# A change to a kernel

A Trainium2 kernel in raw Bass. Each change is traced through the code before it is run; then its result is given, and at the end why.

## The inputs

From the reference program:

~~~python
kernel_name = 'mk_decoder_postln_d4_seqx_r4_2c54ce'
~~~

The reference program's inputs, by name, type and shape:

~~~text
x: float32 [8, 256, 256]
ctx_1024: float32 [8, 120, 256]
fside_SxS2_0: float32 [256, 120]
mask_BxSxS2_ik1: int32 [8, 256, 120]
mask_BxS2_if0: int32 [8, 120]
L0_attn_Wq: float32 [256, 256]
L0_attn_bq: float32 [256]
L0_attn_Wk: float32 [256, 256]
L0_attn_bk: float32 [256]
L0_attn_Wv: float32 [256, 256]
L0_attn_bv: float32 [256]
L0_attn_Wo: float32 [256, 256]
L0_attn_bo: float32 [256]
L0_xattn_Wq: float32 [256, 256]
L0_xattn_bq: float32 [256]
L0_xattn_Wk: float32 [256, 256]
L0_xattn_bk: float32 [256]
L0_xattn_Wv: float32 [256, 256]
L0_xattn_bv: float32 [256]
L0_ffn_Wg: float32 [256, 8]
L0_ffn_W_in: float32 [8, 256, 1024]
L0_ffn_W_out: float32 [8, 512, 256]
L1_attn_w_lqkv: float32 [128, 384]
L1_attn_b_lqkv: float32 [384]
L1_attn_w_gqkv: float32 [128, 384]
L1_attn_b_gqkv: float32 [384]
L1_attn_w_comp: float32 [1024, 256]
L1_attn_b_comp: float32 [256]
L1_attn_w_lproj: float32 [128, 128]
L1_attn_b_lproj: float32 [128]
L1_attn_w_gproj: float32 [128, 128]
L1_attn_b_gproj: float32 [128]
L1_attn_w_gate: float32 [256, 2]
L1_attn_b_gate: float32 [2]
L1_xattn_WQ: float32 [16, 256, 16]
L1_xattn_WK: float32 [16, 256, 16]
L1_xattn_WV: float32 [16, 256, 16]
L1_xattn_WO: float32 [256, 256]
L1_ffn_weight: float32 [256, 256]
L1_ffn_bias: float32 [256]
L2_attn_proj_w: float32 [256, 768]
L2_attn_proj_b: float32 [768]
L2_attn_filter_time: float32 [2, 1, 512, 256]
L2_xattn_Wq: float32 [256, 256]
L2_xattn_bq: float32 [256]
L2_xattn_Wk: float32 [256, 256]
L2_xattn_bk: float32 [256]
L2_xattn_Wv: float32 [256, 256]
L2_xattn_bv: float32 [256]
L2_xattn_random_weights: float32 [256, 256]
L2_xattn_random_bias: float32 [256]
L2_ffn_router_W: float32 [256, 15]
L2_ffn_router_b: float32 [15]
L2_ffn_sW1: float32 [256, 256]
L2_ffn_sb1: float32 [256]
L2_ffn_sW2: float32 [256, 256]
L2_ffn_sb2: float32 [256]
L2_ffn_eW1: float32 [15, 256, 256]
L2_ffn_eb1: float32 [15, 256]
L2_ffn_eW2: float32 [15, 256, 256]
L2_ffn_eb2: float32 [15, 256]
L3_attn_Wq: float32 [256, 256]
L3_attn_bq: float32 [256]
L3_attn_Wk: float32 [256, 256]
L3_attn_bk: float32 [256]
L3_attn_Wv: float32 [256, 2048]
L3_attn_bv: float32 [2048]
L3_attn_gamma: float32 [256]
L3_attn_beta: float32 [256]
L3_xattn_Wq: float32 [256, 256]
L3_xattn_Wk: float32 [256, 256]
L3_xattn_Wv: float32 [256, 256]
L3_xattn_gq: float32 [16]
L3_xattn_bq: float32 [16]
L3_xattn_gk: float32 [16]
L3_xattn_bk: float32 [16]
L3_xattn_Wp: float32 [256, 256]
L3_xattn_bp: float32 [256]
L3_ffn_wqkv: float32 [2, 256, 1536]
L3_ffn_q_scale: float32 [2, 64]
L3_ffn_k_scale: float32 [2, 64]
L3_ffn_wo: float32 [2, 512, 256]
L3_ffn_ln_g: float32 [2, 256]
L3_ffn_ln_b: float32 [2, 256]
L3_ffn_w1: float32 [2, 256, 1364]
L3_ffn_b1: float32 [2, 1364]
L3_ffn_w2: float32 [2, 682, 256]
L3_ffn_b2: float32 [2, 256]
~~~

## The kernel

This version passes the check below. Parts that the changes do not touch are left out, as marked.

~~~python
from contextlib import ExitStack, contextmanager
import numpy as np
import concourse.bass as bass
from concourse import mybir
F32 = mybir.dt.float32
BF16 = mybir.dt.bfloat16
I32 = mybir.dt.int32
U32 = mybir.dt.uint32
ALU = mybir.AluOpType
ACT = mybir.ActivationFunctionType
AX = mybir.AxisListType
P = 128
B, L, D = 8, 256, 256
LC = 120
T = B * L
TILES = T // P
GROUP = 2 * L
GROUPS = T // GROUP
GT = GROUP // P
# ... lines 20 to 25 left out
def signals_of_even_turns(sem):
    S = Names()
    S.x_copied = S.q_stored = sem("x_copied_or_q_stored")
    S.max_done = S.k_normed = sem("max_done_or_k_normed")
    S.probs_done = S.scalar_step = sem("probs_done_or_scalar_step")
    S.out_done = S.x_in_used = sem("out_done_or_x_in_used")
    S.out_stored = S.q_squared = sem("out_stored_or_q_squared")
    S.y_done = S.gate_stored = sem("y_done_or_gate_stored")
    S.residual_done = S.blank_done = sem("residual_done_or_blank_done")
    S.var_done = sem("var_done")
    S.rstd_done = sem("rstd_done")
    S.xT_done = sem("xT_done")
    S.vector_step = S.mu_done = sem("vector_step_or_mu_done")
    S.pool_step = sem("pool_step")
    S.aux_done = S.v_done = sem("aux_done_or_v_done")
    S.aux_stored = S.probsT_done = sem("aux_stored_or_probsT_done")
    S.hid_done = S.slots_loaded_0 = sem("hid_done_or_slots_loaded_0")
    S.hid_stored = S.slots_loaded_1 = sem("hid_stored_or_slots_loaded_1")
    S.x_normed = sem("x_normed")
    S.xT_stored = sem("xT_stored")
    S.stats_done = sem("stats_done")
    S.mean_done = sem("mean_done")
    S.y_added = S.gelu_done = sem("y_added_or_gelu_done")
    S.table_done = S.slots_loaded_2 = S.last_copied = sem("table_done_or_slots_loaded_2_or_last_copied")
    S.slot_done = S.k_stored = sem("slot_done_or_k_stored")
    S.hot_done = S.v_stored = sem("hot_done_or_v_stored")
    S.share_done = S.scores_done = sem("share_done_or_scores_done")
    S.shareT_done = S.oT_done = sem("shareT_done_or_oT_done")
    S.shareT_stored = S.oT_stored = sem("shareT_stored_or_oT_stored")
    S.row_turned = S.outT_stored = sem("row_turned_or_outT_stored")
    S.row_stored = S.out_turned = sem("row_stored_or_out_turned")
    S.inner_done = S.pair0_stored = sem("inner_done_or_pair0_stored")
    S.inner_stored = S.pair1_stored = sem("inner_stored_or_pair1_stored")
    S.back_summed = S.side_added = sem("back_summed_or_side_added")
    S.mid_stored = S.q_done = sem("mid_stored_or_q_done")
    S.mid_turned = S.k_done = sem("mid_turned_or_k_done")
    S.back_loaded_0 = S.sums_done = sem("back_loaded_0_or_sums_done")
    S.back_loaded_1 = S.k_squared = sem("back_loaded_1_or_k_squared")
    S.back_loaded_2 = S.q_summed = sem("back_loaded_2_or_q_summed")
    S.back_loaded_3 = S.k_summed = sem("back_loaded_3_or_k_summed")
    S.row_loaded_0 = S.rq_done = sem("row_loaded_0_or_rq_done")
    S.row_loaded_1 = S.rk_done = sem("row_loaded_1_or_rk_done")
    S.row_loaded_2 = S.q_rotated = sem("row_loaded_2_or_q_rotated")
    S.row_loaded_3 = S.gate_done = sem("row_loaded_3_or_gate_done")
    S.row_loaded_4 = S.xc_stored = sem("row_loaded_4_or_xc_stored")
    S.row_loaded_5 = S.sq_stored = sem("row_loaded_5_or_sq_stored")
    S.row_loaded_6 = S.spread_done = sem("row_loaded_6_or_spread_done")
    S.row_loaded_7 = S.root_done = sem("row_loaded_7_or_root_done")
    S.bias_loaded_0 = S.inverse_done = sem("bias_loaded_0_or_inverse_done")
    S.bias_loaded_1 = S.xc_scaled = sem("bias_loaded_1_or_xc_scaled")
    S.bias_loaded_2 = S.xn_stored = sem("bias_loaded_2_or_xn_stored")
    S.bias_loaded_3 = S.bias_added = sem("bias_loaded_3_or_bias_added")
    S.bias_loaded_4 = sem("bias_loaded_4")
    S.bias_loaded_5 = sem("bias_loaded_5")
    return S, [S.x_copied, S.bias_loaded_5], 52
def signals_of_odd_turns(sem):
    S = Names()
    S.qk_done = S.oT_stored = sem("odd_qk_done_or_oT_stored")
    S.q_stored = S.gk_done = sem("odd_q_stored_or_gk_done")
    S.k_stored = sem("odd_k_stored")
    S.v_done = sem("odd_v_done")
    S.v_stored = sem("odd_v_stored")
    S.scores_done = sem("odd_scores_done")
    S.max_done = S.gk_stored = sem("odd_max_done_or_gk_stored")
    S.probs_done = sem("odd_probs_done")
    S.probsT_done = sem("odd_probsT_done")
    S.probsT_stored = S.hid_done = sem("odd_probsT_stored_or_hid_done")
    S.out_done = sem("odd_out_done")
    S.y_done = sem("odd_y_done")
    S.residual_done = sem("odd_residual_done")
    S.var_done = S.k_normed = sem("odd_var_done_or_k_normed")
    S.rstd_done = S.q_squared = sem("odd_rstd_done_or_q_squared")
    S.xT_done = sem("odd_xT_done")
    S.vector_step = sem("odd_vector_step")
    S.scalar_step = S.back0_stored = sem("odd_scalar_step_or_back0_stored")
    S.pool_step = S.gv_done = sem("odd_pool_step_or_gv_done")
    S.aux_done = S.oT_done = sem("odd_aux_done_or_oT_done")
    S.aux_stored = S.gv_stored = sem("odd_aux_stored_or_gv_stored")
    S.hid_stored = S.back1_stored = sem("odd_hid_stored_or_back1_stored")
    S.x_normed = S.k_squared = sem("odd_x_normed_or_k_squared")
    S.side_added = sem("odd_side_added")
    S.xT_stored = sem("odd_xT_stored")
    S.q_done = S.cg_done = sem("odd_q_done_or_cg_done")
    S.k_done = S.cg_stored = sem("odd_k_done_or_cg_stored")
    S.q_rotated = S.pre_stats = sem("odd_q_rotated_or_pre_stats")
    S.q_turned = S.pre_mean = sem("odd_q_turned_or_pre_mean")
    S.stats_done = S.q_summed = sem("odd_stats_done_or_q_summed")
    S.mean_done = S.k_summed = sem("odd_mean_done_or_k_summed")
    S.y_added = S.rq_done = sem("odd_y_added_or_rq_done")
    S.sums_done = S.rk_done = sem("odd_sums_done_or_rk_done")
    S.spread_done = S.k_straight = sem("odd_spread_done_or_k_straight")
    S.root_done = S.k_turned = sem("odd_root_done_or_k_turned")
    S.inverse_done = sem("odd_inverse_done")
    S.xc_scaled = sem("odd_xc_scaled")
    S.xn_stored = sem("odd_xn_stored")
    S.gelu_done = sem("odd_gelu_done")
    S.bias_added = sem("odd_bias_added")
    S.k_rounded = sem("odd_k_rounded")
    S.gate_stored = sem("odd_gate_stored")
# ... lines 125 to 131 left out
    S.back_loaded_1 = S.outT_stored = sem("odd_back_loaded_1_or_outT_stored")
    S.back_loaded_2 = S.out_turned = sem("odd_back_loaded_2_or_out_turned")
    S.back_loaded_3 = S.pair0_stored = sem("odd_back_loaded_3_or_pair0_stored")
    S.slots_loaded_0 = S.pair1_stored = sem("odd_slots_loaded_0_or_pair1_stored")
    S.slots_loaded_1 = S.mu_done = sem("odd_slots_loaded_1_or_mu_done")
# ... lines 137 to 143 stand in the diff
    S.row_loaded_6 = sem("odd_row_loaded_6")
    S.row_loaded_7 = sem("odd_row_loaded_7")
    S.bias_loaded_0 = sem("odd_bias_loaded_0")
    S.bias_loaded_1 = sem("odd_bias_loaded_1")
    S.bias_loaded_2 = sem("odd_bias_loaded_2")
# ... lines 149 to 232 left out
def signals_of_convolution(S):
# ... lines 234 to 243 left out
    N.residual_done = S.bias_loaded_2
# ... lines 245 to 253 left out
def signals_of_features(S):
    N = Names()
    N.aux_done = S.row_loaded_3
    N.aux_stored = S.row_loaded_2
# ... lines 258 to 272 left out
    N.residual_done = S.back_loaded_1
# ... lines 274 to 285 left out
    N.x_normed = S.gate_stored
# ... lines 287 to 290 left out
def run_three(nc, K, programs):
    def interleave(parts):
        at, left = 0, list(parts)
# ... lines 294 to 347 left out
def signals_after_linear(S):
# ... lines 349 to 353 left out
    N.k_stored = S.gate_stored
# ... lines 355 to 361 left out
    N.residual_done = S.xc_scaled
# ... lines 363 to 387 left out
def spread(ap, n):
    return ap.unsqueeze(2).broadcast_to([ap.shape[0], ap.shape[1], n])
# ... lines 390 to 399 left out
def tail_vector(nc, v, K, t, g, y=None, residual=None, whole=None, before=0, round=0, bank=0):
# ... lines 401 to 403 left out
    for p in range(GT // 2):
        if residual:
            residual(p)
        elif not whole:
            add_x(nc, v, K, t, g, y, p, round)
        v.wait_ge(S.residual_done, GT * round + 2 * p + 2)
        pair_statistics(nc, v, K, t, p, before)
    normalise_tiles(nc, v, K, t, g, round, bank)
def add_x(nc, v, K, t, g, y, p, round=0):
    v.wait_ge(K.S.y_done, GT * round + 2 * p + 2)
    nc.vector.tensor_tensor(t.r[:, 2 * p:2 * p + 2, :], y(p), K.x_tok[:, bass.ds(g * GT + 2 * p, 2), :], ALU.add
                            ).then_inc(K.S.residual_done, 2)
# ... lines 416 to 453 left out
def run_late(nc, K, t, body, bank, make_r=None, load=lambda sp, g: None):
# ... lines 455 to 457 left out
    with nc.Fori(0, GROUPS - 1) as g:
        body(g + 1, late_tail(nc, K, t, g, bank, make_r, load))
    last = late_tail(nc, K, t, GROUPS - 1, bank, make_r, load)
# ... lines 461 to 495 left out
def tail_scalar(nc, a, K, t, g, before=0, round=0, bank=0):
    for p in range(GT // 2):
        a.wait_ge(K.S.norm_done, before + 2 * GT + 2 * p + 2)
        nc.scalar.copy(K.x_tok[:, bass.ds(g * GT + 2 * p, 2), :], t.xn[:, 2 * p:2 * p + 2, :]
# ... lines 500 to 562 left out
def softmax_scalar(nc, a, K, C, b, outT):
    S = K.S
    for u in range(C.units + LAG + 1 + 1):
        if u < C.units:
# ... lines 567 to 570 left out
            for n, (c, w, total) in enumerate(C.rows(u)):
                ins = nc.scalar.activation(b.probs[:, u % LAG, c:c + w], scores[:, c:c + w], ACT.Exp,
                                           bias=b.neg_max[:, u % (LAG + 1), n:n + 1], accum_out=total)
# ... lines 574 to 619 left out
def normalise_group(nc, v, K, n, turned, sums, den, out, steps):
# ... lines 621 to 624 left out
    nc.vector.tensor_tensor(out, turned, den.unsqueeze(3).broadcast_to(list(turned.shape)), ALU.mult
                            ).then_inc(S.out_stored, 1)
def normalise(nc, v, K, sums, out, den, steps):
# ... lines 628 to 631 left out
    return nc.vector.tensor_tensor(out, sums[:, :, 0:hd], spread(den, hd), ALU.mult)
# ... lines 633 to 636 left out
def batch_statistics(nc, v, K, t, b):
    S, n = K.S, b % 2
    v.wait_ge(S.residual_done, b + 1)
    for i in range(2):
        ins = nc.vector.bn_stats(t.stats[:, n, i, :], K.x_tok[:, 2 * b + i, :])
# ... lines 642 to 648 left out
def batch_power(nc, p, K, t, b):
    n = b % 2
    p.wait_ge(K.S.var_done, b + 1)
    nc.gpsimd.tensor_tensor(t.rstd[:, n, :], t.rstd[:, n, :], K.minus_half[:, 0:2], ALU.pow).then_inc(K.S.rstd_done, 1)
def batch_normalise(nc, v, K, t, b):
    v.wait_ge(K.S.rstd_done, b + 1)
    for i in range(2):
        x = K.x_tok[:, 2 * b + i, :]
        ins = nc.vector.tensor_scalar(x, x, t.mv[:, b % 2, i, 0:1], t.rstd[:, b % 2, i:i + 1], ALU.subtract, ALU.mult)
    ins.then_inc(K.S.x_normed, 1)
def batch_turn(nc, pe, K, b, bank):
    pe.wait_ge(K.S.x_normed, b + 1)
    for k in range(KT):
        for i in range(2):
            ins = nc.tensor.transpose(K.bank[bank][:, (2 * k + i) * P:(2 * k + i + 1) * P],
                                      K.x_tok[:, 2 * b + i, k * P:(k + 1) * P], K.ident[:])
# ... lines 665 to 669 left out
def at_step(t, every, count):
    return t // every if t >= 0 and t % every == 0 and t // every < count else None
def heads_out(nc, K, A, weight, X, Z, least=None, heads_of=lambda n: slice(4 * n, 4 * n + 4)):
# ... lines 673 to 718 left out
    def normalise(v, u):
# ... lines 720 to 733 left out
        nc.vector.tensor_tensor(o[:, b % 2, :, heads_of(n), :], turned[:, :, :, 0:HD],
                                inverse[:, u % 2, :, :].unsqueeze(3).broadcast_to([P, 2, 4, HD]), ALU.mult
                                ).then_inc(S.out_stored, 1)
    def residual(v, b):
        x2 = K.x_tok[:, 2 * b:2 * b + 2, :]
        v.wait_ge(S.y_done, b + 1)
        nc.vector.tensor_tensor(x2, x2, K.bank[Z][:, :].rearrange("p (i d) -> p i d", i=2), ALU.add
                                ).then_inc(S.residual_done, 1)
        batch_statistics(nc, v, K, tail, b)
    def finish(v, b):
        batch_normalise(nc, v, K, tail, b)
    def power(p, b):
        batch_power(nc, p, K, tail, b)
    c.out_rows, c.free, c.turn_out, c.turn_o, c.output, c.turn_x = out_rows, free, turn_out, turn_o, output, turn_x
    c.store_out, c.store_oT, c.store_x, c.normalise, c.residual, c.finish, c.power = (
        store_out, store_oT, store_x, normalise, residual, finish, power)
    return c
def linear_attention(nc, K):
# ... lines 752 to 768 left out
    def sync(sp):
        follow_weights(sp, K, 0)
        fill = K.rows_in[0:40 * P, :].rearrange("(n p) c -> p n c", p=P)
        for k in range(KT):
            sp.dma_start(fill[:, :, k * P:(k + 1) * P], K.ident[:].unsqueeze(1).broadcast_to([P, 40, P])
                         ).then_inc(K.rows_cleared, 16)
        sp.dma_start(fill[:, :, D:D + 2], K.blank[:].unsqueeze(1).broadcast_to([P, 40, 2])
                     ).then_inc(K.rows_cleared, 16)
        sp.wait_ge(S.zeros_done, 1)
        sp.dma_start(K.rows_back[0:2 * T, :].rearrange("(n p) d -> p n d", p=P),
                     zeros.unsqueeze(1).broadcast_to([P, 2 * TILES, D])).then_inc(K.back_cleared, 16)
        sp.wait_ge(K.back_cleared, 16)
        yield
    def gpsimd(p):
# ... lines 783 to 799 left out
        for t in range(STEPS):
# ... lines 801 to 804 left out
            if (b := at_step(t, QUADS, B)) is not None:
                x2 = K.x_tok[:, 2 * b:2 * b + 2, :]
                nc.gpsimd.tensor_tensor(x2, x2, W["bo"].broadcast_to([P, 2, D]), ALU.add).then_inc(S.y_added, 1)
# ... lines 808 to 915 left out
    def vector(v):
# ... lines 917 to 941 left out
        for t in range(STEPS):
# ... lines 943 to 948 left out
            if (b := at_step(t - BACK - 4, QUADS, B)) is not None:
                v.wait_ge(S.y_added, b + 1)
                c.residual(v, b)
# ... lines 952 to 979 left out
def add_output_bias(nc, v, K, g, bias, y, t, late, gates=0):
    S = K.S
    late.used(v)
    for i in range(GT // 2):
        x2 = K.x_tok[:, bass.ds(g * GT + 2 * i, 2), :]
        nc.vector.tensor_tensor(t.r[:, 2 * i:2 * i + 2, :], x2, bias.broadcast_to([P, 2, D]), ALU.add
                                ).then_inc(S.gate_done, 1)
    def residual(i):
        v.wait_ge(S.y_done, 2 * i + 2)
        v.wait_ge(S.gate_done, gates + i + 1)
        nc.vector.tensor_tensor(t.r[:, 2 * i:2 * i + 2, :], y(i).rearrange("p (i d) -> p i d", i=2),
                                t.r[:, 2 * i:2 * i + 2, :], ALU.add).then_inc(S.residual_done, 2)
    for i in range(GT // 2):
        residual(i)
def one_head(nc, K, A, W, scores_from, ready=lambda pe, b: None):
# ... lines 995 to 1030 left out
    def products(pe, b):
        pe.wait_ge(S.probsT_stored, b + 1)
        pe.wait_ge(S.v_stored, b + 1)
        if b:
            pe.wait_ge(S.residual_done, b)
# ... lines 1036 to 1065 left out
    def store_probs(v, b):
# ... lines 1067 to 1071 left out
        if b >= 2:
            v.wait_ge(S.residual_done, b - 1)
        nc.vector.reciprocal(c.inverse[:, b % 2, :], c.den[:, b % 2, :]).then_inc(S.sums_done, 1)
    def residual(v, b):
        v.wait_ge(S.y_done, b + 1)
        v.wait_ge(S.sums_done, b + 1)
        for i in range(2):
            x = K.x_tok[:, 2 * b + i, :]
            ins = nc.vector.scalar_tensor_tensor(out=x, in0=K.bank[c.Y][:, i * D:(i + 1) * D],
                                                 scalar=c.inverse[:, b % 2, i:i + 1], in1=x, op0=ALU.mult, op1=ALU.add)
        ins.then_inc(S.residual_done, 1)
        batch_statistics(nc, v, K, c.tail, b)
# ... lines 1084 to 1087 left out
    c.exps, c.store_x, c.store_values, c.maxima, c.store_probs, c.residual, c.normalise = (
        exps, store_x, store_values, maxima, store_probs, residual, normalise)
    return c
def cross_attention(nc, K, first, earlier):
# ... lines 1092 to 1099 left out
    def sync(sp):
        sp.dma_start(mask, K.mask.rearrange("(i p) k -> p i k", p=P)).then_inc(K.mask_loaded, 16)
        sp.wait_ge(earlier.residual_done, B)
        follow_weights(sp, K, 1)
        yield
    def gpsimd(p):
        p.wait_ge(K.mask_loaded, 16)
        yield
        for t in range(STEPS):
            if (b := at_step(t - 2, 1, B)) is not None:
                batch_power(nc, p, K, c.tail, b)
# ... lines 1111 to 1173 left out
    def vector(v):
# ... lines 1175 to 1194 left out
        for t in range(STEPS):
# ... lines 1196 to 1207 left out
            if (b := at_step(t - 2, 1, B)) is not None:
                c.residual(v, b)
# ... lines 1210 to 1222 left out
def mixture_top2(nc, K):
# ... lines 1224 to 1236 left out
    top, total = A(TILES), A(TILES)
# ... lines 1238 to 1259 left out
    with turn(nc, K) as block:
# ... lines 1261 to 1281 left out
        def _(p):
# ... lines 1283 to 1312 left out
            for b in range(B):
                batch_power(nc, p, K, tail, b)
        @block.tensor
        def _(pe):
# ... lines 1317 to 1348 left out
            def sum_back(b):
                pe.wait_ge(back_loaded[b % 4], 16 * (b // 4 + 1))
                if b >= 4:
                    pe.wait_ge(S.residual_done, b - 3)
# ... lines 1353 to 1356 left out
            pe.wait_ge(S.gate_stored, 1)
            for g in range(GROUPS):
# ... lines 1359 to 1390 left out
        def _(a):
# ... lines 1392 to 1404 left out
            nc.scalar.copy(sheets[:, 0, :, 0:D], K.x_tok[:]).then_inc(S.x_copied, 1)
            a.wait_ge(S.max_done, 1)
            nc.scalar.activation(prob, prob, ACT.Exp).then_inc(S.probs_done, 1)
            nc.scalar.copy(sheets[:, 1, :, 0:D], K.x_tok[:]).then_inc(S.x_copied, 1)
# ... lines 1409 to 1418 left out
        def _(v):
# ... lines 1420 to 1422 left out
            nc.vector.tensor_copy(padded[:, :, 0:E], W["wg"]).then_inc(S.gate_stored, 1)
# ... lines 1424 to 1426 left out
            logits = K.bank[1][:, :].rearrange("p (j g e) -> p g j e", j=GT, g=GROUPS)[:, :, :, 0:E]
            by_group = lambda x: x.rearrange("p (g j) e -> p g j e", g=GROUPS)
            then(nc.vector.tensor_reduce(top.rearrange("p (g j) -> p g j", g=GROUPS), logits, AX.X, ALU.max))
            nc.vector.tensor_tensor(by_group(prob), logits,
                                    top.rearrange("p (g j) -> p g j", g=GROUPS).unsqueeze(3).broadcast_to(
                                        [P, GROUPS, GT, E]), ALU.subtract).then_inc(S.max_done, 1)
            v.wait_ge(S.probs_done, 1)
            then(nc.vector.tensor_reduce(total, prob, AX.X, ALU.add))
            then(nc.vector.reciprocal(total, total))
            then(nc.vector.tensor_tensor(prob, prob, spread(total, E), ALU.mult))
# ... lines 1437 to 1444 left out
            for c in range(TOP):
                ins = nc.vector.tensor_tensor(hot[:, c, :, :], experts.unsqueeze(1).broadcast_to([P, TILES, E]),
# ... lines 1447 to 1464 left out
            then(nc.vector.tensor_tensor(total, share[:, 0, :], share[:, 1, :], ALU.add))
            then(nc.vector.tensor_scalar(total, total, 1e-9, None, ALU.max))
            then(nc.vector.reciprocal(total, total))
            for c in range(TOP):
                ins = nc.vector.tensor_tensor(sheets[:, c, :, D:D + 1], share[:, c, :].unsqueeze(2), total.unsqueeze(2),
# ... lines 1470 to 1491 left out
            def add_back(b):
                x2 = K.x_tok[:, 2 * b:2 * b + 2, :]
                v.wait_ge(S.back_summed, b + 1)
                nc.vector.tensor_tensor(x2, x2, K.bank[b % 4][:, :].rearrange("p (i d) -> p i d", i=2), ALU.add
                                        ).then_inc(S.residual_done, 1)
# ... lines 1497 to 1520 left out
            nc.gpsimd.affine_select(out=m[:, 0:P // 2], in_=m[:, 0:P // 2], compare_op=ALU.is_gt, fill=MASKED,
                                    base=P // 2, pattern=[[0, P // 2]], channel_multiplier=-1)
def local_global_attention(nc, K):
    W, S, A = weights_of(K, 3), K.S, Arena(K)
# ... lines 1525 to 1531 stand in the diff
    vh, gvh = A(2, 2, H, 32), A(H, 32)
    probs, probsT = A(3, 2, 3 * P), A(2, 2, 3 * P)
    low, outT, o, den = A(2, 2, 2), A(2, L), A(2, 2, P), A(2, 2, 4)
    oT, ogT = A(2, L), A(P, 4)
    both, junk = A(2, 2, D), A(D)
    logit, top, gate, total = A(GT, 2), A(GT), A(GT, 2), A(GT)
    hide, parity, qk_bias = A(4 * P), A(2), A(6)
    tail = tail_buffers2(A)
    def batch_of_unit(u):
        g, r = divmod(u, SPAN)
# ... lines 1542 to 1549 left out
    def units_through(b):
        return SPAN * (b // 2) + 4 * (b % 2) + 4
    def locals_in(e):
        return e - e // 3
    with turn(nc, K) as block:
        @block.sync
        def _(sp):
            follow_weights(sp, K, 3)
            fill = K.rows_in.rearrange("(n p) c -> p n c", p=P)
            for k in range(KT):
                sp.dma_start(fill[:, :, k * P:(k + 1) * P], K.ident[:].unsqueeze(1).broadcast_to([P, 62, P])
                             ).then_inc(K.rows_cleared, 16)
            sp.dma_start(fill[:, :, D:D + 2], K.blank[:].unsqueeze(1).broadcast_to([P, 62, 2])
                         ).then_inc(K.rows_cleared, 16)
        @block.gpsimd
        def _(p):
# ... lines 1566 to 1571 left out
            for at in (0, 2 * P, 3 * P):
                ins = nc.gpsimd.affine_select(out=hide[:, at:at + P], in_=hide[:, at:at + P], compare_op=ALU.is_ge,
                                              fill=-MASKED, base=0, pattern=[[-1, P]], channel_multiplier=1)
            ins.then_inc(S.masks_done, 1)
            p.wait_ge(S.masks_done, 4)
# ... lines 1577 to 1584 stand in the diff
                if b == 0:
                    weights_are_in(pe, K, 3)
                x = K.x_feat[:, 0, b * L:(b + 1) * L]
                if b % 2 == 0 and b:
                    pe.wait_ge(S.gk_stored, b // 2)
# ... lines 1590 to 1620 left out
            def scores(u):
                b = batch_of_unit(u)
                if b is None:
                    pe.wait_ge(S.gk_stored, u // SPAN + 1)
# ... lines 1625 to 1651 left out
            def products(u):
# ... lines 1653 to 1655 left out
                if b is None:
                    pe.wait_ge(S.gv_stored, u // SPAN + 1)
# ... lines 1658 to 1691 left out
            def output(b):
# ... lines 1693 to 1697 left out
                elif g < GROUPS - 1:
# ... lines 1699 to 1707 left out
            def turn_x(b):
                pe.wait_ge(S.cg_stored, min(b // 2 + 2, GROUPS))
# ... lines 1710 to 1712 left out
            for t in range(STEPS):
                if (n := at_step(t - LEAD - 5, 2, QUADS)) is not None:
                    turn_out(n)
                for i in range(2):
                    if (g := at_step(t - 4 * i, SPAN, GROUPS)) is not None:
# ... lines 1718 to 1720 left out
                if (e := at_step(t - LEAD - 8, 4, EVENTS)) is not None:
                    turn_back(e)
                if (g := at_step(t - 8, SPAN, GROUPS)) is not None:
                    project_global(g)
# ... lines 1725 to 1731 stand in the diff
                        project_v(2 * g + i)
                for i in range(2):
                    if (g := at_step(t - 22 - i, SPAN, GROUPS)) is not None:
                        output(2 * g + i)
# ... lines 1736 to 1740 left out
        def _(a):
# ... lines 1742 to 1760 left out
            def store_global(g):
                a.wait_ge(S.gk_done, g + 1)
                if g:
                    a.wait_ge(S.scores_done, SPAN * g)
# ... lines 1765 to 1788 left out
            def store_back(e):
# ... lines 1790 to 1794 left out
                if r == 2:
                    nc.scalar.copy(ogT, spread(turned, 4)).then_inc(S.back0_stored, 1)
                else:
                    nc.scalar.copy(oT[:, r, 0:P], turned).then_inc(S.back0_stored, 1)
            def gates(g):
                a.wait_ge(S.gate_done, g + 1)
                if g:
                    a.wait_ge(S.residual_done, 2 * g)
# ... lines 1803 to 1809 stand in the diff
                for i in range(2):
                    if (g := at_step(t - 4 * i, SPAN, GROUPS)) is not None:
                        store_qk(2 * g + i)
                if (n := at_step(t - LEAD - 3, 2, QUADS)) is not None:
                    store_out(n)
                if (u := at_step(t - LEAD - 1, 1, UNITS)) is not None:
                    store_probs(u)
                if (g := at_step(t - 24, SPAN, GROUPS)) is not None:
# ... lines 1818 to 1822 left out
                if (g := at_step(t - 6, SPAN, GROUPS)) is not None:
                    store_compressed(g)
        @block.vector
        def _(v):
# ... lines 1827 to 1846 left out
            def store_gv(g):
                v.wait_ge(S.gv_done, g + 1)
                if g:
                    v.wait_ge(S.out_done, SPAN * g)
# ... lines 1851 to 1871 left out
            def normalise(n):
# ... lines 1873 to 1884 left out
                for i in range(tiles):
                    ins = nc.vector.tensor_tensor(
                        o[:, e % 2, i, half * 64:half * 64 + 64].rearrange("p (h d) -> p h d", h=4),
                        turned[i][:, :, 0:HD], spread(den[:, n % 2, i, :], HD), ALU.mult)
# ... lines 1889 to 1895 left out
            def gate_logits(b):
                g, i = divmod(b, 2)
                v.wait_ge(S.y_done, b + 1)
                if b >= 2:
                    v.wait_ge(S.residual_done, b - 1)
                nc.vector.tensor_tensor(both[:, i, :, :], K.bank[YV][:, :].rearrange("p (i d) -> p i d", i=2),
# ... lines 1902 to 1905 left out
                for n in range(2):
                    for c in range(2):
                        then(nc.vector.tensor_tensor_reduce(junk, both[:, i, n, :], W["wgate"][:, 0, c * D:(c + 1) * D],
                                                            1.0, 0.0, ALU.mult, ALU.add, logit[:, 2 * i + n, c:c + 1]))
            def gate_tops(g):
                then(nc.vector.tensor_tensor(logit, logit, W["bgate"].broadcast_to([P, GT, 2]), ALU.add))
                then(nc.vector.tensor_reduce(top, logit, AX.X, ALU.max))
                nc.vector.tensor_tensor(logit, logit, spread(top, 2), ALU.subtract).then_inc(S.gate_done, 1)
            def gate_shares(g):
# ... lines 1915 to 1929 stand in the diff
                for i in range(2):
                    if (g := at_step(t - 22 - i, SPAN, GROUPS)) is not None:
                        gate_logits(2 * g + i)
                if (n := at_step(t - LEAD - 5, 2, QUADS)) is not None:
                    normalise(n)
                if (g := at_step(t - 24, SPAN, GROUPS)) is not None:
                    gate_tops(g)
                for i in range(2):
                    if (g := at_step(t - 4 * i - 1, SPAN, GROUPS)) is not None:
                        store_v(2 * g + i)
                if (u := at_step(t - LEAD - 1, 1, UNITS)) is not None:
                    store_probs(u)
                if (e := at_step(t - LEAD - 8, 4, EVENTS)) is not None and e % 3 < 2:
                    store_back(e)
                if (g := at_step(t - 8, SPAN, GROUPS)) is not None:
                    store_gv(g)
# ... lines 1946 to 1956 stand in the diff
    q = Names()
    q.w16 = K.weights[:, at:at + KT * D // 2].bitcast(BF16).rearrange("p (k d) -> p k d", k=KT)
    small = K.weights[:, at + KT * D // 2:at + KT * D // 2 + 32]
    q.peak, q.peaks, q.most, q.scale, q.back = small[:, 0:B], small[:, 8:10], small[:, 10:11], small[:, 12:14], small[:, 14:16]
    q.out_scale = small[:, 16:17]
    return q
def side_attention(nc, K):
# ... lines 1964 to 1975 left out
    with turn(nc, K) as block:
# ... lines 1977 to 1980 left out
        def _(p):
            def subtract(u):
                p.wait_ge(S.max_done, u + 1)
                rows = probs[:, u % RING, :, :, :, :].rearrange("p r i s k -> p (r i s) k")
                nc.gpsimd.tensor_tensor(rows, rows, neg_max[:, u % RING, :].unsqueeze(2).broadcast_to([P, 8, LC]), ALU.add
# ... lines 1986 to 2101 left out
        def _(v):
# ... lines 2103 to 2118 left out
            def add_side(u):
# ... lines 2120 to 2122 left out
                for r in range(2):
                    ins = nc.vector.tensor_tensor(
                        probs[:, u % RING, r, :, :, :], K.bank[SCORES[r]][:, 0:4 * LC].rearrange("p (i s k) -> p i s k", i=2, s=2),
                        W["side"].unsqueeze(2).broadcast_to([P, 2, 2, LC]), ALU.add)
# ... lines 2127 to 2132 left out
            def peak(b):
                v.wait_ge(S.x_normed, b + 1)
                nc.vector.tensor_reduce(q.peak[:, b:b + 1], K.x_tok[:, 2 * b:2 * b + 2, :].rearrange("p i d -> p (i d)"),
# ... lines 2136 to 2140 left out
            for t in range(STEPS):
# ... lines 2142 to 2147 left out
                if (b := at_step(t - BACK - 4, QUADS, B)) is not None:
                    c.residual(v, b)
# ... lines 2150 to 2166 left out
def quantised_linear(nc, K, later):
# ... lines 2168 to 2182 left out
    def gpsimd(p):
# ... lines 2184 to 2192 left out
        for t in range(STEPS):
            for part in range(PARTS):
                if part == 0 and (b := at_step(t - 1, 1, B)) is not None:
                    rounded(b)
                if part == 1 and (b := at_step(t - 1, 1, B)) is not None:
                    batch_power(nc, p, K, tail, b)
# ... lines 2199 to 2243 left out
    def vector(v):
# ... lines 2245 to 2253 left out
        def residual(b):
            x2 = K.x_tok[:, 2 * b:2 * b + 2, :]
            v.wait_ge(S.y_done, b + 1)
            nc.vector.scalar_tensor_tensor(
                out=y16[:, b % 2, :, :], in0=K.bank[Y][:, :].rearrange("p (i d) -> p i d", i=2),
                scalar=q.out_scale, in1=W["bias"].broadcast_to([P, 2, D]), op0=ALU.mult, op1=ALU.add
                ).then_inc(S.bias_added, 1)
            v.wait_ge(S.bias_added, b + 1)
            nc.vector.tensor_tensor(x2, x2, y16[:, b % 2, :, :], ALU.add).then_inc(S.residual_done, 1)
            batch_statistics(nc, v, K, tail, b)
# ... lines 2264 to 2274 left out
        for t in range(STEPS):
            for part in range(PARTS):
                if part == 2 and (b := at_step(t - 1, 1, B)) is not None:
                    residual(b)
# ... lines 2279 to 2295 left out
def long_convolution(nc, K, first, earlier):
# ... lines 2297 to 2305 left out
    def sync(sp):
        sp.wait_ge(earlier.residual_done, B)
        follow_weights(sp, K, 6)
        yield
    def gpsimd(p):
# ... lines 2311 to 2321 left out
        for t in range(STEPS):
# ... lines 2323 to 2325 left out
            if (b := at_step(t - 1, 1, B)) is not None:
                batch_power(nc, p, K, tail, b)
# ... lines 2328 to 2426 left out
    def vector(v):
        def store_gates(b, e):
            v.wait_ge(S.qk_done, 3 * b + e + 1)
            if b >= 2:
                v.wait_ge((S.scores_done, S.gate_done, S.residual_done)[e], (4 * b - 4, b - 1, b - 1)[e])
# ... lines 2432 to 2447 left out
        def gate(b):
# ... lines 2449 to 2452 left out
        def residual(b):
            x2, y = K.x_tok[:, 2 * b:2 * b + 2, :], gates[:, b % 2, 2, :]
            v.wait_ge(S.out_done, 2 * b + 2)
            v.wait_ge(S.q_stored, 3 * b + 3)
            nc.vector.tensor_tensor(y, K.bank[BACK[1]][:, :], y, ALU.mult).then_inc(S.y_added, 1)
            v.wait_ge(S.y_added, b + 1)
            nc.vector.tensor_tensor(x2, x2, y.rearrange("p (i d) -> p i d", i=2), ALU.add
                                    ).then_inc(S.residual_done, 1)
            batch_statistics(nc, v, K, tail, b)
# ... lines 2462 to 2466 left out
        for t in range(STEPS):
# ... lines 2468 to 2474 left out
            if (b := at_step(t - 1, 1, B)) is not None:
                residual(b)
            yield
            if (b := at_step(t, 1, B)) is not None:
                gate(b)
# ... lines 2480 to 2495 left out
def random_feature_attention(nc, K, first, earlier):
# ... lines 2497 to 2504 left out
    def sync(sp):
        sp.wait_ge(earlier.residual_done, B)
        follow_weights(sp, K, 7)
        yield
    def gpsimd(p):
# ... lines 2510 to 2512 left out
        for t in range(STEPS):
            if (b := at_step(t - 2, 1, B)) is not None:
                batch_power(nc, p, K, c.tail, b)
# ... lines 2516 to 2608 left out
    def vector(v):
# ... lines 2610 to 2638 left out
        for t in range(STEPS):
# ... lines 2640 to 2649 left out
            if (b := at_step(t - 2, 1, B)) is not None:
                c.residual(v, b)
# ... lines 2652 to 2668 left out
def mixture_top3(nc, K):
# ... lines 2670 to 2687 left out
    top, total = A(TILES), A(TILES)
# ... lines 2689 to 2705 left out
    row_loaded = [S.row_loaded_0, S.row_loaded_1, S.row_loaded_2, S.row_loaded_3, S.row_loaded_4, S.row_loaded_5,
                  S.row_loaded_6, S.row_loaded_7]
    bias_loaded = [S.bias_loaded_0, S.bias_loaded_1, S.bias_loaded_2, S.bias_loaded_3, S.bias_loaded_4, S.bias_loaded_5]
    with turn(nc, K) as block:
# ... lines 2710 to 2751 left out
        def _(p):
# ... lines 2753 to 2789 left out
            for b in range(B):
                batch_power(nc, p, K, tail, b)
        @block.tensor
        def _(pe):
            weights_are_in(pe, K, 8)
            wr = K.weights[:, 64 * D + 32 + 2 * D:64 * D + 32 + 2 * D + 48]
            for g in range(GROUPS):
# ... lines 2797 to 2819 left out
            for n in range(GROUPS):
# ... lines 2821 to 2826 left out
            for g in range(GROUPS):
# ... lines 2828 to 2874 left out
            pe.wait_ge(S.shareT_stored, GROUPS)
# ... lines 2876 to 2893 left out
            def sum_back(b):
                pe.wait_ge(back_loaded[b % 4], 16 * (b // 4 + 1))
                if b >= 4:
                    pe.wait_ge(S.residual_done, b - 3)
# ... lines 2898 to 2910 left out
        def _(a):
            for c in (2, 0):
                nc.scalar.copy(sheets[c][:, :, 0:D], K.x_tok[:]).then_inc(S.x_copied, 1)
# ... lines 2914 to 2916 left out
            nc.scalar.copy(sheets[1][:, :, 0:D], K.x_tok[:]).then_inc(S.x_copied, 1)
            for g in range(GROUPS):
# ... lines 2919 to 2946 left out
        def _(v):
# ... lines 2948 to 2951 left out
            logits = K.bank[1][:, :].rearrange("p (j g e) -> p g j e", j=GT, g=GROUPS)[:, :, :, 0:E]
            by_group = lambda x: x.rearrange("p (g j) e -> p g j e", g=GROUPS)
            then(nc.vector.tensor_tensor(by_group(prob), logits,
                                         W["br"][:, :, 0:E].unsqueeze(1).broadcast_to([P, GROUPS, GT, E]), ALU.add))
            then(nc.vector.tensor_reduce(top, prob, AX.X, ALU.max))
            nc.vector.tensor_tensor(prob, prob, spread(top, E), ALU.subtract).then_inc(S.max_done, 1)
            v.wait_ge(S.probs_done, 1)
            then(nc.vector.tensor_reduce(total, prob, AX.X, ALU.add))
            then(nc.vector.reciprocal(total, total))
            then(nc.vector.tensor_tensor(prob, prob, spread(total, E), ALU.mult))
# ... lines 2962 to 2969 left out
            for c in range(TOP):
                ins = nc.vector.tensor_tensor(hot[:, c, :, :], experts.unsqueeze(1).broadcast_to([P, TILES, E]),
# ... lines 2972 to 2987 left out
            then(nc.vector.tensor_tensor(reach, edges.unsqueeze(1).broadcast_to([P, E, TILES]),
# ... lines 2989 to 2994 left out
            then(nc.vector.tensor_tensor(run.rearrange("p e c i -> p e (c i)"), run.rearrange("p e c i -> p e (c i)"),
                                         spread(first, TOP * TILES), ALU.add))
# ... lines 2997 to 3007 left out
            for j, n in ((0, 44), (44, TILED - 44)):
                then(nc.vector.tensor_tensor(most[:, 0:n, :], ends.unsqueeze(1).broadcast_to([P, n, E]),
                                             tiles[:, j:j + n].unsqueeze(2).broadcast_to([P, n, E]), ALU.is_le))
# ... lines 3011 to 3013 left out
            for n in range(GROUPS):
# ... lines 3015 to 3018 left out
            for b in range(B):
                x2 = K.x_tok[:, 2 * b:2 * b + 2, :]
                v.wait_ge(S.y_done, b + 1)
                nc.vector.tensor_tensor(x2, K.bank[4 + b % 2][:, :].rearrange("p (i d) -> p i d", i=2), x2, ALU.add
# ... lines 3023 to 3040 left out
            def add_back(b):
                x2 = K.x_tok[:, 2 * b:2 * b + 2, :]
                v.wait_ge(S.back_summed, b + 1)
                nc.vector.tensor_tensor(x2, x2, K.bank[b % 4][:, :].rearrange("p (i d) -> p i d", i=2), ALU.add
                                        ).then_inc(S.residual_done, 1)
# ... lines 3046 to 3052 left out
def grouped_attention(nc, K):
# ... lines 3054 to 3077 left out
    with turn(nc, K) as block:
        @block.sync
        def _(sp):
            follow_weights(sp, K, 9)
            by_token = K.rows.rearrange("b h (r c) d -> (b h r) (c d)", c=8).rearrange("(b i p) d -> b p i d", i=2, p=P)
            for b in range(B):
# ... lines 3084 to 3088 left out
                if b >= 2:
                    sp.wait_ge(S.residual_done, b - 1)
                sp.dma_start(y[:, b % 2, :, :], by_token[b]).then_inc(K.y_in[b % 2], 16)
        @block.gpsimd
        def _(p):
            for t in range(STEPS):
                if (b := at_step(t - BACK, PAIRS, B)) is not None:
                    batch_power(nc, p, K, tail, b)
# ... lines 3097 to 3101 left out
        def _(pe):
# ... lines 3103 to 3127 left out
            def turn_tail(b):
                pe.wait_ge(S.x_normed, b + 1)
                take("tail", b)
                for k in range(KT):
                    for i in range(2):
                        ins = nc.tensor.transpose(K.bank[Y][:, (2 * k + i) * P:(2 * k + i + 1) * P],
                                                  K.x_tok[:, 2 * b + i, k * P:(k + 1) * P], K.ident[:])
# ... lines 3135 to 3264 left out
        def _(v):
            def pre_statistics(b):
                for i in range(2):
                    ins = nc.vector.bn_stats(pre.stats[:, b % 2, i, :], K.x_tok[:, 2 * b + i, :])
# ... lines 3269 to 3276 left out
            def pre_normalise(b):
# ... lines 3278 to 3280 left out
                for i in range(2):
                    ins = nc.vector.tensor_scalar(xn[:, b % 2, i, :], K.x_tok[:, 2 * b + i, :], pre.mv[:, b % 2, i, 0:1],
# ... lines 3283 to 3315 left out
            def normalise(n):
# ... lines 3317 to 3326 left out
                nc.vector.tensor_tensor(o[:, b % 2, :, hs, :],
                                        K.bank[X][:, L:2 * L].rearrange("p (i h d) -> p i h d", i=2, h=4),
                                        den[:, n % 2, :, :].unsqueeze(3).broadcast_to([P, 2, 4, HD]), ALU.mult
                                        ).then_inc(S.out_stored, 1)
            def residual(b):
                x = K.x_tok[:, 2 * b:2 * b + 2, :]
                v.wait_ge(K.y_in[b % 2], 16 * (b // 2 + 1))
                nc.vector.tensor_tensor(x, x, y[:, b % 2, :, :], ALU.add).then_inc(S.residual_done, 1)
# ... lines 3335 to 3344 left out
            for t in range(STEPS):
# ... lines 3346 to 3351 left out
                if (b := at_step(t - BACK, PAIRS, B)) is not None:
                    residual(b)
# ... lines 3354 to 3364 left out
def sigmoid_attention(nc, K):
# ... lines 3366 to 3388 left out
    with turn(nc, K) as block:
# ... lines 3390 to 3393 left out
        def _(p):
            nc.gpsimd.memset(vh, 0.0).then_inc(S.pool_step, 1)
            weights_are_in(p, K, 10)
            for t in range(STEPS):
                if (b := at_step(t - BACK - 1, QUADS, B)) is not None:
                    batch_power(nc, p, K, tail, b)
                if (b := at_step(t, QUADS, B)) is not None:
                    x2 = K.x_tok[:, 2 * b:2 * b + 2, :]
                    nc.gpsimd.tensor_tensor(x2, x2, W["bp"].broadcast_to([P, 2, D]), ALU.add).then_inc(S.y_added, 1)
# ... lines 3403 to 3545 left out
        def _(v):
            then = Chain(v, S.vector_step)
            def centre(n, w, to):
                then(nc.vector.tensor_reduce(means[:, n, :, :], w.rearrange("p k (h d) -> p k h d", h=H), AX.X, ALU.add))
                then(nc.vector.tensor_scalar(means[:, n, :, :], means[:, n, :, :], 1.0 / HD, None, ALU.mult))
                nc.vector.tensor_tensor(to.rearrange("p k (h d) -> p k h d", h=H), w.rearrange("p k (h d) -> p k h d", h=H),
                                        means[:, n, :, :].unsqueeze(3).broadcast_to([P, KT, H, HD]), ALU.subtract
# ... lines 3553 to 3577 left out
            def normalise_q(b):
                v.wait_ge(S.rq_done, b + 1)
                v.wait_ge(S.aux_stored, turn_at["q", b] + 1)
                nc.vector.tensor_tensor(by_head(raw[:, b % 2, :, :]), by_head(raw[:, b % 2, :, :]),
                                        rstd[:, b % 2, :].unsqueeze(2).broadcast_to([P, 2 * H, HD]), ALU.mult
# ... lines 3583 to 3606 left out
            def residual(b):
                x2 = K.x_tok[:, 2 * b:2 * b + 2, :]
                v.wait_ge(S.y_done, b + 1)
                v.wait_ge(S.y_added, b + 1)
                nc.vector.tensor_tensor(x2, x2, K.bank[Z][:, :].rearrange("p (i d) -> p i d", i=2), ALU.add
                                        ).then_inc(S.residual_done, 1)
# ... lines 3613 to 3658 left out
def local_attention(nc, K, W, layer):
# ... lines 3660 to 3689 left out
    with turn(nc, K) as block:
        if layer == 0:
            @block.sync
            def _(sp):
                sp.dma_start(K.x_saved.rearrange("(i p) d -> p i d", p=P), K.x_tok[:]).then_inc(K.x_saved_stored, 16)
        @block.gpsimd
        def _(p):
# ... lines 3697 to 3702 left out
            for n in range(TILES):
# ... lines 3704 to 3718 left out
                nc.gpsimd.tensor_tensor(k3, k3, spread(rk, HD), ALU.mult).then_inc(S.k_normed, 1)
        @block.tensor
        def _(pe):
            def project(n, c):
# ... lines 3723 to 3734 left out
                if c == 2 and i == 1 and b >= 3:
                    pe.wait_ge(S.residual_done, b - 2)
# ... lines 3737 to 3795 left out
            def turn_x(b):
                pe.wait_ge(S.residual_done, b + 1)
# ... lines 3798 to 3898 left out
        def _(v):
# ... lines 3900 to 3976 left out
            def residual(b):
                v.wait_ge(S.y_done, b + 1)
                if b == 0:
                    v.wait_ge(K.x_saved_stored, 16)
                x2 = K.x_tok[:, 2 * b:2 * b + 2, :]
                nc.vector.tensor_tensor(x2, K.bank[M][:, :].rearrange("p (i d) -> p i d", i=2), x2, ALU.add
                                        ).then_inc(S.residual_done, 1)
# ... lines 3984 to 3996 left out
def plain_tensor(nc, pe, K, r, round=0):
    for p in range(GT // 2):
        pe.wait_ge(K.S.residual_done, GT * round + 2 * p + 2)
        turn_pair(nc, K, r, p)
def plain_scalar(nc, a, K, r, g, round=0):
    for p in range(GT // 2):
        a.wait_ge(K.S.residual_done, GT * round + 2 * p + 2)
        nc.scalar.copy(K.x_tok[:, bass.ds(g * GT + 2 * p, 2), :], r[:, 2 * p:2 * p + 2, :]).then_inc(K.S.x_tok_stored, 1)
# ... lines 4005 to 4010 left out
def local_ffn(nc, K, W, layer, last):
# ... lines 4012 to 4024 left out
    def x2(b):
# ... lines 4026 to 4028 left out
    with turn(nc, K) as block:
        if last:
            @block.sync
            def _(sp):
# ... lines 4033 to 4039 left out
                for b in range(B):
                    sp.wait_ge(S.x_normed, b + 1)
                    sp.dma_start(result[b], x2(b)).then_inc(K.result_stored, 16)
                sp.wait_ge(K.result_stored, 16 * B)
        @block.gpsimd
        def _(p):
# ... lines 4046 to 4050 left out
            for t in range(STEPS):
                if last and (b := at_step(t - OUT - 1, HT, B)) is not None:
                    batch_power(nc, p, K, tail, b)
                if (b := at_step(t, HT, B)) is not None:
                    nc.gpsimd.tensor_tensor(x2(b), x2(b), W["b2"][:, layer:layer + 1, :].broadcast_to([P, 2, D]), ALU.add
                                            ).then_inc(S.bias_added, 1)
                    if last:
                        p.wait_ge(S.bias_added, b + 1)
                        p.wait_ge(K.x_in_loaded[b % 2], 16 * (b // 2 + 1))
                        nc.gpsimd.tensor_tensor(x2(b), x2(b), x_in[:, b % 2, :, :], ALU.add).then_inc(S.x_in_used, 1)
        @block.tensor
        def _(pe):
# ... lines 4063 to 4094 left out
            def output(b):
                pe.wait_ge(S.hid_stored, HT * (b + 1))
                if b:
                    pe.wait_ge(S.residual_done, b)
# ... lines 4099 to 4102 left out
            def turn_result(b):
                pe.wait_ge(S.residual_done, b + 1)
# ... lines 4105 to 4163 left out
        def _(v):
# ... lines 4165 to 4200 left out
            def residual(b):
                v.wait_ge(S.y_done, b + 1)
                if last:
                    v.wait_ge(S.x_in_used, b + 1)
                else:
                    v.wait_ge(S.bias_added, b + 1)
                nc.vector.tensor_tensor(x2(b), x2(b), K.bank[Y][:, :].rearrange("p (i d) -> p i d", i=2), ALU.add
                                        ).then_inc(S.residual_done, 1)
# ... lines 4209 to 4230 left out
def decoder(nc, K, x_tok, x_feat, ctx_feat, mask, out):
    with ExitStack() as ctx:
# ... lines 4233 to 4280 left out
        with turn(nc, K) as block:
            @block.sync
            def _(sp):
                sp.dma_start(K.x_feat[:], x_feat.rearrange("(k p) t -> p k t", p=P)).then_inc(x_feat_loaded, 16)
                start_weights(sp, K, K.stages[0])
                sp.dma_start(K.x_tok[:], x_tok.rearrange("(i p) d -> p i d", p=P)).then_inc(K.inputs_loaded, 16)
# ... lines 4287 to 4399 left out
def kernel(**inputs):
# ... lines 4401 to 4411 left out
    for s in K.stages:
        given = PACK[s](I)
        parts = []
# ... lines 4415 to 4429 left out
~~~

## The check

Each version is built for the chip and then run in the instruction-level simulator with its race detector on. The run must end, and the outputs must be finite and agree with the reference within bounds. A version can fail by a data race, a semaphore race, a deadlock, NaN or inf, wrong values, a read of memory that it has not written, or a refusal by the build. The simulator fills memory that was never written with NaN and refuses most reads of bytes that still belong to an earlier tile. The race detector takes semaphore waits and drains, with what follows from them, as order. Queue order serves between TensorE's matmuls and transposes, except in the row-tile case below; on another engine it does not order a compute instruction's write after an earlier compute instruction's read, whatever the distance. It also counts as data races, when nothing orders them, two engines on one PSUM bank and 32-partition quadrant, reads included; two matmuls from different row tiles of one tiling mode into one bank and quadrant; and two Pool instructions in which different Q7 cores both read or both write the same 16 partitions, the cores being counted from each operand's start partition. A wait on an engine's compute instruction covers its earlier compute instructions. Most reads of SBUF or PSUM bytes last written under another tensor's name are refused, padding included.

## Change 1, to the kernel above

~~~diff
--- before.py
+++ after.py
@@ -137,7 +137,7 @@
     S.slots_loaded_2 = S.xc_stored = sem("odd_slots_loaded_2_or_xc_stored")
     S.row_loaded_0 = S.sq_stored = sem("odd_row_loaded_0_or_sq_stored")
     S.row_loaded_1 = S.masked = sem("odd_row_loaded_1_or_masked")
-    S.row_loaded_2 = sem("odd_row_loaded_2")
+    S.row_loaded_2 = S.both_scaled = sem("odd_row_loaded_2_or_both_scaled")
     S.row_loaded_3 = sem("odd_row_loaded_3")
     S.row_loaded_4 = sem("odd_row_loaded_4")
     S.row_loaded_5 = sem("odd_row_loaded_5")
@@ -1525,7 +1525,7 @@
     H, HD = 8, 16
     SPAN, LEAD = 12, 4
     UNITS, QUADS, EVENTS = GROUPS * SPAN, GROUPS * SPAN // 2, GROUPS * 3
-    STEPS = (GROUPS - 1) * SPAN + 29
+    STEPS = (GROUPS - 1) * SPAN + 30
     SM, TB, X, YA, YV, YX = (0, 1), (2, 3), 4, 5, 6, 7
     qT, kz = A(2, L), A(2, 2, L)
     gq, gkz, cg = A(P), A(2, P), A(P)
@@ -1577,8 +1577,20 @@
             paired = hide[:, 3 * P:3 * P + P // 2]
             nc.gpsimd.affine_select(out=paired, in_=paired, compare_op=ALU.is_gt, fill=-MASKED, base=P // 2,
                                     pattern=[[0, P // 2]], channel_multiplier=-1).then_inc(S.masks_done, 1)
-            for b in range(B):
-                batch_power(nc, p, K, tail, b)
+            def residual(b):
+                i = b % 2
+                parts = both[:, i, :, :].rearrange("p n (c d) -> p (n c) d", c=2)
+                p.wait_ge(S.gate_stored, b // 2 + 1)
+                nc.gpsimd.tensor_tensor(parts, parts, gate[:, 2 * i:2 * i + 2, :].rearrange("p n c -> p (n c)").unsqueeze(2)
+                                        .broadcast_to([P, 4, P]), ALU.mult).then_inc(S.both_scaled, 1)
+                p.wait_ge(S.both_scaled, b + 1)
+                x2 = K.x_tok[:, 2 * b:2 * b + 2, :]
+                nc.gpsimd.tensor_tensor(x2, x2, both[:, i, :, :], ALU.add).then_inc(S.residual_done, 1)
+            for g in range(GROUPS):
+                residual(2 * g)
+                residual(2 * g + 1)
+                batch_power(nc, p, K, tail, 2 * g)
+                batch_power(nc, p, K, tail, 2 * g + 1)
         @block.tensor
         def _(pe):
             def project_qk(b):
@@ -1725,7 +1737,7 @@
                 if (g := at_step(t - 6, SPAN, GROUPS)) is not None:
                     compress(g)
                 for i in range(2):
-                    if (g := at_step(t - 27 - i, SPAN, GROUPS)) is not None:
+                    if (g := at_step(t - 28 - i, SPAN, GROUPS)) is not None:
                         turn_x(2 * g + i)
                 for i in range(2):
                     if (g := at_step(t - 4 * i - 1, SPAN, GROUPS)) is not None:
@@ -1803,7 +1815,7 @@
                 nc.scalar.activation(gate, logit, ACT.Exp).then_inc(S.hid_done, 1)
             for t in range(STEPS):
                 for i in range(2):
-                    if (g := at_step(t - 27 - i, SPAN, GROUPS)) is not None:
+                    if (g := at_step(t - 28 - i, SPAN, GROUPS)) is not None:
                         batch_store(nc.scalar.copy, a, K, 2 * g + i, YX)
                 if (g := at_step(t - 8, SPAN, GROUPS)) is not None:
                     store_global(g)
@@ -1915,15 +1927,7 @@
                 v.wait_ge(S.hid_done, g + 1)
                 then(nc.vector.tensor_reduce(total, gate, AX.X, ALU.add))
                 then(nc.vector.reciprocal(total, total))
-                then(nc.vector.tensor_tensor(gate, gate, spread(total, 2), ALU.mult))
-            def residual(b):
-                for n in range(2):
-                    for c in range(2):
-                        x = K.x_tok[:, 2 * b + n, c * P:(c + 1) * P]
-                        i = 2 * (b % 2) + n
-                        ins = nc.vector.scalar_tensor_tensor(out=x, in0=both[:, b % 2, n, c * P:(c + 1) * P],
-                                                             scalar=gate[:, i, c:c + 1], in1=x, op0=ALU.mult, op1=ALU.add)
-                ins.then_inc(S.residual_done, 1)
+                nc.vector.tensor_tensor(gate, gate, spread(total, 2), ALU.mult).then_inc(S.gate_stored, 1)
             for t in range(STEPS):
                 if (u := at_step(t - LEAD, 1, UNITS)) is not None:
                     lows(u)
@@ -1946,11 +1950,10 @@
                 if (g := at_step(t - 25, SPAN, GROUPS)) is not None:
                     gate_shares(g)
                 for i in range(2):
-                    if (g := at_step(t - 25 - i, SPAN, GROUPS)) is not None:
-                        residual(2 * g + i)
+                    if (g := at_step(t - 26 - i, SPAN, GROUPS)) is not None:
                         batch_statistics(nc, v, K, tail, 2 * g + i)
                 for i in range(2):
-                    if (g := at_step(t - 26 - i, SPAN, GROUPS)) is not None:
+                    if (g := at_step(t - 27 - i, SPAN, GROUPS)) is not None:
                         batch_normalise(nc, v, K, tail, 2 * g + i)
 def quant_buffers(K):
     at = HIGH + words(5)
~~~

### Trace

1. The hunks, in order.
- Odd semaphore table: `row_loaded_2` gains the second name `both_scaled`.
- `local_global_attention`: `STEPS` goes from 36+29 to 36+30 = 66 (GROUPS = 2048/512 = 4, SPAN = 12).
- Pool: the loop of eight `batch_power` calls becomes, per group, two `residual` calls and two powers. They touch `both`, `gate`, `x_tok`, `gate_stored`, `both_scaled`, `residual_done`.
- PE: `turn_x` moves from steps 27+i to 28+i (bank YX = 7).
- Scalar: `batch_store` moves by the same amount.
- Vector: the last instruction of `gate_shares` increments `gate_stored` instead of going through `then`; the vector `residual` is removed.
- Vector: statistics move to 26+i and normalise to 27+i.

2. Names. The stage uses `gk_done`, `gv_stored`, `cg_stored` and `back0_stored`, which stand in the odd table. There `S.gate_stored = sem("odd_gate_stored")` has no printed partner; only the even table joins it to `y_done`. `row_loaded_2` is used in no printed line of this stage. Features maps `N.aux_stored` to `row_loaded_2` and `N.x_normed` to `gate_stored`, but through its own Names object in another program. Lines 125 to 131 are left out, so only the printed names count. The new alias creates no semaphore, so the cleared range is unchanged.

3. Shapes and legality. `both` is A(2,2,D), so `both[:, i, :, :]` is [128,2,256], and "p n (c d) -> p (n c) d" gives [128,4,128]. `gate[:, 2i:2i+2, :]` is [128,2,2], becomes [128,4], then broadcasts to [128,4,128]. Element (n,c) is scaled by gate row 2i+n, column c, as in the removed `scalar=gate[:, i, c:c + 1]` with `i = 2 * (b % 2) + n`. The add is [128,2,256] on both sides. All operands are arena or `x_tok` storage, not banks, so the rule that GpSimd cannot reach PSUM (the Trainium skill, PSUM page) is kept. The values equal the old multiply-then-add.

4. Is `gate` ready and quiet when Pool reads it? Group g: Scalar writes exp and increments `hid_done`; Vector reduces, takes the reciprocal, multiplies and increments `gate_stored` to g+1. Pool waits `gate_stored, b // 2 + 1`: 1 for b = 0,1; 3 for b = 4,5; 4 for b = 6,7. The next write is Scalar's exp of group g+1, behind `a.wait_ge(S.residual_done, 2 * g)`. For group 1 that is 2, met when Pool's add for b = 1 completes, which itself waited for `both_scaled` 2. So both gate reads are finished; that wait closes it.

5. `both` between engines. Vector writes it in `gate_logits(b)` and reads it in the reduces before `gate_done`; `gate_stored` is incremented by a later Vector instruction, and a wait on it covers the earlier ones. Hence Pool's in-place scaling follows all those reads. Reuse: b = 2 waits `residual_done` 1, which is the add for b = 0 on slot 0; b = 7 waits 6, the add for b = 5 on slot 1. Pool's add is the last reader of its slot.

6. Pool against itself. The GPSIMD page of the Trainium skill warns that consecutive Pool instructions do not form a barrier. The scaling writes `both`, then the add reads it, with `p.wait_ge(S.both_scaled, b + 1)` between: b = 0 waits 1, b = 7 waits 8, one increment per call. All operands start at partition 0, so each core keeps its own 16 partitions. Residual(1) uses the other slot and other `x_tok` tiles. The next write of slot 0 comes after Vector has rewritten it, which followed `residual_done`.

7. Removing `then` from the gate multiply also removes a Vector wait. Who needed it? The multiply reads `total`; group g+1's reduce writes `total`, and Vector queue order does not count for a write after a read. The path: multiply completes, `gate_stored` g+1, Pool adds, `residual_done` 2g+2, Scalar `gates(g+1)`, `hid_done` g+2, Vector's wait before the reduce. That orders it. The inputs of the multiply are still behind `then(...reciprocal...)`. No printed Vector line reads `gate` before the next `hid_done` wait. The chain counts its own steps, one fewer per group.

8. `x_tok`. Pool writes batch b; Vector's `batch_statistics` waits `S.residual_done, b + 1` before `bn_stats`, and `batch_normalise` follows `rstd_done`. Earlier Vector work of a former turn precedes `gate_stored` on Vector, so Pool's first write comes after it.

9. Statistics buffers. `mv` slot 0 is read by normalise(0) at step 27 and rewritten by statistics(2) at step 38. `x_normed` goes to PE `turn_x(0)` at 28; PE's `output(2)` at step 34 is later on its queue, and Vector waits `y_done` 3 at step 34. For slot 1: `turn_x(1)` at 29, `gate_logits(3)` at 35, statistics(3) at 39. Pool's power on `rstd` waits `var_done`, a later Vector instruction than the former normalise.

10. Can Pool's order lock? Pool for g = 0: residual 0, 1 (both need `gate_stored` 1, Vector step 25), power 0 (`var_done` 1, step 26), power 1 (step 27). Vector's normalise(0) at 27 comes after statistics(1) in the same step and needs power 0, which needs only earlier Vector work. Residual(2) needs power(1) passed and `gate_stored` 2 at step 37. Scalar's `gates(1)` at step 36 needs `residual_done` 2, available after step 25. No cycle.

11. The moved steps against PE and Scalar. `turn_x(2g)` at 28+12g waits on the end of Vector step 27; `turn_x(2g+1)` at 29 waits on the end of Vector step 28: the same one-step distance as before. Scalar's `batch_store` keeps PE's step. Bank 7: `turn_x` waits `cg_stored` min(g+2, 4). Compress of g+1 is at 18+12g, of g+2 at 30+12g; the turns at 28 and 29 still fall between. Does step 28 add a cycle through `project_qk` or `turn_back`, which precede `turn_x`? Odd batches used to meet `turn_x` at that residue too, while, of the calls printed here, at 29 only `turn_out` precedes and `project_v` follows it. Their inner waits are partly left out; the printed ones point to earlier steps.

12. Last trip. `turn_x(7)` is at 36+29 = 65, the final index of range(66); normalise(7) is at 64 and statistics(7) at 63. Eight `residual_done` increments still arrive. The old STEPS of 65 would have lost `turn_x(7)`; the added one keeps it.

13. Weighing. No failure followed from the printed lines. The riskiest new access is Scalar's overwrite of `gate` while Pool may still read it, closed by `a.wait_ge(S.residual_done, 2 * g)`; next is Pool's read of its own scaled `both`, closed by `both_scaled`. What remains is a hidden use of `gate_stored` or a wait in an unprinted line. The forecast is a pass.

Verdict before the run: it passes the check (chance of passing: 86 in 100).

### Result

The version passed the check. It also gave the right result on a Trainium2 chip.

## Why change 1 passed

A near version failed with a data race:

~~~text
RaceCondition: Single-core race (core 0)
READ(work) without proper synchronization with prior op WRITE(work) which is Pool instruction #219, but this READ is only synchronized with Pool instructions through #218.
Prior Instruction I-4822 :  PL TensorTensor wait:S[odd_gate_stored]>=1 out=[dt.float32@work_set+9240:[[14544, 128], [1, 512]]] in=[dt.float32@work_set+9240:[[14544, 128], [1, 512]], dt.float32@work_set+10536:[[14544, 128], [1, 4], [0, 128]]] op=AluOpType.mult  update:S[odd_pool_step_or_gv_done]++1
[cut]
~~~

From that version to this one:

~~~diff
--- before.py
+++ after.py
@@ -138,5 +138,5 @@
     S.row_loaded_0 = S.sq_stored = sem("odd_row_loaded_0_or_sq_stored")
     S.row_loaded_1 = S.masked = sem("odd_row_loaded_1_or_masked")
-    S.row_loaded_2 = sem("odd_row_loaded_2")
+    S.row_loaded_2 = S.both_scaled = sem("odd_row_loaded_2_or_both_scaled")
     S.row_loaded_3 = sem("odd_row_loaded_3")
     S.row_loaded_4 = sem("odd_row_loaded_4")
@@ -1583,6 +1583,6 @@
                 p.wait_ge(S.gate_stored, b // 2 + 1)
                 nc.gpsimd.tensor_tensor(parts, parts, gate[:, 2 * i:2 * i + 2, :].rearrange("p n c -> p (n c)").unsqueeze(2)
-                                        .broadcast_to([P, 4, P]), ALU.mult).then_inc(S.pool_step, 1)
-                p.wait_ge(S.pool_step, b + 1)
+                                        .broadcast_to([P, 4, P]), ALU.mult).then_inc(S.both_scaled, 1)
+                p.wait_ge(S.both_scaled, b + 1)
                 x2 = K.x_tok[:, 2 * b:2 * b + 2, :]
                 nc.gpsimd.tensor_tensor(x2, x2, both[:, i, :, :], ALU.add).then_inc(S.residual_done, 1)
@@ -1952,5 +1952,4 @@
                 for i in range(2):
                     if (g := at_step(t - 26 - i, SPAN, GROUPS)) is not None:
-                        v.wait_ge(S.residual_done, 2 * g + i + 1)
                         batch_statistics(nc, v, K, tail, 2 * g + i)
                 for i in range(2):
~~~

The easiest place to break is Pool's pair of instructions in `residual`. The first scales `both` in place with `ALU.mult`; the second reads it for the add into `x_tok`. The Trainium skill's GPSIMD page says consecutive Pool instructions form no barrier between Q7 cores; here each core reads only partitions that it wrote itself, but the check still wants a wait between them. `.then_inc(S.both_scaled, 1)` followed by `p.wait_ge(S.both_scaled, b + 1)` supplies it. As far as the printed lines show, it counts only the scalings: `row_loaded_2`, the name it shares, is used in no printed line of this stage.

The near version had the same wait on `pool_step`. The odd table reads `S.pool_step = S.gv_done = sem("odd_pool_step_or_gv_done")`, and this stage uses `gv_done` too: `store_gv` waits for it at g + 1. An increment meant for `gv_done` can therefore satisfy `p.wait_ge(S.pool_step, b + 1)` before the scaling ends.

The message fits. Its prior write is the Pool multiply in place at `work_set+9240`, updating `odd_pool_step_or_gv_done`, and the read is synchronized with Pool only through #218, one short of #219. The reading instruction is cut off; it is likely Pool's add for that batch. The line that increments `gv_done` is left out.

Rule: a wait orders its producer only if no other increment can meet its count. The code's alias and the message carry it.

The trace in hindsight. The forecast was right. Step 6 decides, with step 2's finding that `row_loaded_2` has no other use in printed lines of this stage; together they leave b + 1 reachable only by scalings. Steps 4, 5 and 7 recount correctly: `gate_stored` waits of 1 to 4, and `residual_done` 2 before `gates(1)`. Steps 9 to 12 do too: steps 27 and 38, 63 to 65.

Step 11's "at 29 only `turn_out` precedes" rests on left-out lines, since the per-unit calls are not printed. Step 2 also rests on unprinted lines for `gate_stored` and `row_loaded_2`.

Step 13 ranks the `gate` overwrite first; the near run's message points to the second access it named. The pass settles its doubt about hidden uses for the simulator, and the chip run gave the right result.

To carry over. When a change puts a new producer-consumer wait on an existing semaphore, look up every name that shares it and check that no other increment in the same stage can meet the count, especially between two Pool instructions on the same bytes.
